# Placement of the true-logit dot products among the score tiles on the Vector engine, in a raw-Bass sampled-softmax loss

A Trainium2 kernel in raw Bass, reviewed for correctness before it was run.

## The reference

~~~python
import numpy as np
import jax
import jax.numpy as jnp
def _softmax(x, axis=-1):
    return jax.nn.softmax(x, axis=axis)
def _gelu(x):
    return jax.nn.gelu(x, approximate=True)
def _silu(x):
    return jax.nn.silu(x)
def _sigmoid(x):
    return jax.nn.sigmoid(x)
def _layernorm(x, axis=-1, eps=1e-05):
    m = jnp.mean(x, axis=axis, keepdims=True)
    v = jnp.var(x, axis=axis, keepdims=True)
    return (x - m) / jnp.sqrt(v + eps)
def _scatter_add(tgt, idx, src, axis=0):
    return tgt.at[idx].add(src)
def _segment_sum(src, seg, n):
    return jax.ops.segment_sum(src, seg, n)
kernel_name = 'mk_rec_standalone_d1_rec_r8_748985'
def setup_inputs(seed: int=0):
    np.random.seed(seed)
    _w = jnp.asarray
    def _rec_inputs():
        import jax
        import jax.numpy as jnp
        _rk = jax.random.key(seed)
        r_movie_id = jax.random.randint(jax.random.fold_in(_rk, 1), (2048, 1), 145, 999883, jnp.int32)
        r_target_movie_id = jax.random.randint(jax.random.fold_in(_rk, 2), (2048, 1), 238, 999973, jnp.int32)
        return (r_movie_id, r_target_movie_id)
    r_movie_id, r_target_movie_id = _rec_inputs()
    def _L0_rec_setup():
        import jax, jax.numpy as jnp
        import numpy as np
        VOCAB = 125000
        EMBED = 64
        BATCH = 1024
        NUM_SAMPLED = 1024
        NEG_INF = -1000000000.0
        def _log_uniform_expected_count(ids, num_sampled, range_max):
            idsf = ids.astype(jnp.float32)
            p = (jnp.log(idsf + 2.0) - jnp.log(idsf + 1.0)) / jnp.log(float(range_max) + 1.0)
            return -jnp.expm1(num_sampled * jnp.log1p(-p))
        key = jax.random.key(seed)
        k1, k2, k3, k4, k5, k6 = jax.random.split(key, 6)
        movie_id = jax.random.randint(k1, (BATCH, 1), 0, VOCAB, dtype=jnp.int32)
        target_movie_id = jax.random.randint(k2, (BATCH, 1), 0, VOCAB, dtype=jnp.int32)
        sampled_ids = jax.random.randint(k3, (NUM_SAMPLED,), 0, VOCAB, dtype=jnp.int32)
        front_emb = jax.random.normal(k4, (VOCAB, EMBED), dtype=jnp.float32) * 0.05
        after_emb = jax.random.normal(k5, (VOCAB, EMBED), dtype=jnp.float32) * 0.05
        after_bias = jax.random.normal(k6, (VOCAB,), dtype=jnp.float32) * 0.05
        return {'movie_id': movie_id, 'target_movie_id': target_movie_id, 'sampled_ids': sampled_ids, 'front_emb': front_emb, 'after_emb': after_emb, 'after_bias': after_bias}
    _L0_rec_all = _L0_rec_setup()
    _L0_rec_in = {k: v for k, v in _L0_rec_all.items() if k in ('sampled_ids', 'front_emb', 'after_emb', 'after_bias')}
    del _L0_rec_all
    return {'r_movie_id': r_movie_id, 'r_target_movie_id': r_target_movie_id, 'L0_rec_sampled_ids': _L0_rec_in['sampled_ids'], 'L0_rec_front_emb': _L0_rec_in['front_emb'], 'L0_rec_after_emb': _L0_rec_in['after_emb'], 'L0_rec_after_bias': _L0_rec_in['after_bias']}
def reference(r_movie_id, r_target_movie_id, L0_rec_sampled_ids, L0_rec_front_emb, L0_rec_after_emb, L0_rec_after_bias):
    import jax
    import jax.numpy as jnp
    def _L0_rec_ref(movie_id, target_movie_id, sampled_ids, front_emb, after_emb, after_bias):
        import jax, jax.numpy as jnp
        import numpy as np
        VOCAB = 125000
        EMBED = 64
        BATCH = 1024
        NUM_SAMPLED = 1024
        NEG_INF = -1000000000.0
        def _log_uniform_expected_count(ids, num_sampled, range_max):
            idsf = ids.astype(jnp.float32)
            p = (jnp.log(idsf + 2.0) - jnp.log(idsf + 1.0)) / jnp.log(float(range_max) + 1.0)
            return -jnp.expm1(num_sampled * jnp.log1p(-p))
        inputs = front_emb[movie_id[:, 0]]
        labels = target_movie_id[:, 0]
        true_w = after_emb[labels]
        true_b = after_bias[labels]
        samp_w = after_emb[sampled_ids]
        samp_b = after_bias[sampled_ids]
        true_logits = jnp.sum(inputs * true_w, axis=-1) + true_b
        sampled_logits = jnp.einsum('bd,sd->bs', inputs, samp_w) + samp_b
        true_logits = true_logits - jnp.log(_log_uniform_expected_count(labels, NUM_SAMPLED, VOCAB))
        sampled_logits = sampled_logits - jnp.log(_log_uniform_expected_count(sampled_ids, NUM_SAMPLED, VOCAB))[None, :]
        hits = sampled_ids[None, :] == labels[:, None]
        sampled_logits = jnp.where(hits, sampled_logits + NEG_INF, sampled_logits)
        logits = jnp.concatenate([true_logits[:, None], sampled_logits], axis=1)
        loss = jax.nn.logsumexp(logits, axis=1) - logits[:, 0]
        return loss
    y = _L0_rec_ref(r_movie_id, r_target_movie_id, L0_rec_sampled_ids, L0_rec_front_emb, L0_rec_after_emb, L0_rec_after_bias)
    return y
_drawn_inputs = setup_inputs
def setup_inputs(seed=0):
    import zlib
    import numpy as np
    out = dict(_drawn_inputs(seed))
    spreads = {}
    factors = {'L0_rec_front_emb': 8.0, 'L0_rec_after_emb': 8.0, 'L0_rec_after_bias': 7.005}
    for name, (base, spread) in spreads.items():
        noise = np.random.default_rng([zlib.crc32(name.encode()), seed]).standard_normal(out[name].shape)
        drawn = base * np.exp(spread * noise) if base else spread * noise
        out[name] = jnp.asarray(drawn.astype(out[name].dtype))
    for name, factor in factors.items():
        out[name] = (out[name] * factor).astype(out[name].dtype)
    return out
~~~

## The kernel before

This version deadlocked:

~~~text
DeadlockException: Deadlock detected!
simulate(): machine quiescent with 11 timeline(s) still parked — deadlock:
  core 0 I-499: parked on SemWait { wait: SyncWait { sync_type: semaphore, id: 138, ant_name: Some("shifted_ok"), wait_mode: sem_ge_imm, wait_value: Some(1), wait_reg: None }, receive_overhead_ns: 8 }
  core 0 I-501: parked on DeviceAcquire { device: Engine { engine: Activation, component: WAIT_STAGE }, role: OTHER, parts: DeviceParts { mask: 65535, mode: 0 } }
  core 0 I-55: parked on SemWait { wait: SyncWait { sync_type: semaphore, id: 142, ant_name: Some("loss_ok"), wait_mode: sem_ge_imm, wait_value: Some(1), wait_reg: None }, receive_overhead_ns: 0 }
  core 0 I-731: parked on SemWait { wait: SyncWait { sync_type: semaphore, id: 137, ant_name: Some("dot_ok"), wait_mode: sem_ge_imm, wait_value: Some(16), wait_reg: None }, receive_overhead_ns: 7 }
  core 0 I-733: parked on DeviceAcquire { device: Engine { engine: DVE, component: WAIT_STAGE }, role: OTHER, parts: DeviceParts { mask: 65535, mode: 0 } }
  core 0 I-735: parked on DeviceAcquire { device: Engine { engine: DVE, component: WAIT_STAGE }, role: OTHER, parts: DeviceParts { mask: 65535, mode: 0 } }
  core 0 I-736: parked on DeviceAcquire { device: Engine { engine: DVE, component: WAIT_STAGE }, role: OTHER, parts: DeviceParts { mask: 65535, mode: 0 } }
  core 0 I-738: parked on DeviceAcquire { device: Engine { engine: DVE, component: WAIT_STAGE }, role: OTHER, parts: DeviceParts { mask: 65535, mode: 0 } }
[cut]
~~~

~~~python
import math
import numpy as np
import concourse.bass as bass
from concourse import mybir
from concourse.alu_op_type import AluOpType as ALU
from contextlib import ExitStack
P = 128
VOCAB = 125000
EMBED = 64
AUG = EMBED + 1
SAMPLES = 1024
BATCH = 2048
SAMPLE_TILES = SAMPLES // P
TILES = BATCH // P
NEG_INF = -1e9
SLOTS = 3
X_GROUPS = [(0, 1), (1, 2)] + [(t, t + 2) for t in range(2, TILES, 2)]
ACT_MASKS = (0, 2, 4, 6, 8, 10, 12, 14, 15)
QUARTERS = 4
GROUP = 4
BANK = 512
CORR = SAMPLE_TILES + TILES
SQRT_HALF = 0.70710677
LOG_P = (0.070376836, -0.1151461, 0.116769984)
LOG_Q = (-0.12420141, 0.14249323, -0.16668057)
LOG_R = (0.20000714, -0.24999994, 0.3333333)
LN2_LOW, LN2_HIGH = -0.00021219444, 0.6933594
def log_uniform_loss(nc, ids, sample_row, front, after, out):
    f32, i32 = mybir.dt.float32, mybir.dt.int32
    ACT = mybir.ActivationFunctionType
    AX = mybir.AxisListType
    ctx = ExitStack()
    with ctx:
        def sb(name, shape, dt=f32):
            return ctx.enter_context(nc.sbuf_tensor(name, shape, dt))
        def sem(name):
            return ctx.enter_context(nc.semaphore(name))
        LAB = SAMPLE_TILES
        MOV = SAMPLE_TILES + TILES
        COLS = MOV + TILES
        id_cols = sb("id_cols", [P, COLS], i32)
        wrap = sb("wrap", [P, COLS])
        wrapped = sb("wrapped", [P, COLS])
        rows = sb("rows", [P, COLS], i32)
        label = sb("label", [P, TILES])
        neg_label = sb("neg_label", [P, TILES])
        sample_ids = sb("sample_ids", [P, SAMPLES], i32)
        ident = sb("ident", [P, P])
        big = sb("big", [P, 1])
        ln_big = sb("ln_big", [P, 1])
        w_rows = sb("w_rows", [P, SAMPLE_TILES, AUG])
        x_rows = sb("x_rows", [P, TILES, AUG])
        t_rows = sb("t_rows", [P, TILES, AUG])
        f32r = mybir.dt.float32r
        wT_high = sb("wT_high", [P, SAMPLES], f32r)
        wT_low = sb("wT_low", [P, SAMPLES], f32r)
        xT = sb("xT", [P, BATCH // P * P], f32r)
        b_cols = sb("b_cols", [P, SAMPLE_TILES])
        b_split = sb("b_split", [P, SAMPLE_TILES, 2], f32r)
        b_parts = sb("b_parts", [P, SAMPLES], f32r)
        ones = sb("ones", [P, P], f32r)
        masks = sb("masks", [P, TILES, SAMPLES])
        prod = sb("prod", [P, TILES, AUG])
        x12 = sb("x12", [P, 2 * CORR])
        expo = sb("expo", [P, 2 * CORR], i32)
        mant_i = sb("mant_i", [P, 2 * CORR], i32)
        small = sb("small", [P, 2 * CORR])
        expf = sb("expf", [P, 2 * CORR])
        mk = sb("mk", [P, 2 * CORR])
        r = sb("r", [P, 2 * CORR])
        r2 = sb("r2", [P, 2 * CORR])
        r3 = sb("r3", [P, 2 * CORR])
        pa = sb("pa", [P, 2 * CORR])
        pq = sb("pq", [P, 2 * CORR])
        pr = sb("pr", [P, 2 * CORR])
        half = sb("half", [P, 2 * CORR])
        logs = sb("logs", [P, 2 * CORR])
        diff = sb("diff", [P, CORR])
        tt = sb("tt", [P, CORR])
        ser = sb("ser", [P, CORR])
        et = sb("et", [P, CORR])
        quot = sb("quot", [P, CORR])
        sel = sb("sel", [P, CORR], i32)
        neg_id = sb("neg_id", [P, CORR])
        log_count = sb("log_count", [P, CORR])
        row_max = sb("row_max", [P, 2, TILES])
        sums = sb("sums", [P, TILES])
        dots = sb("dots", [P, TILES])
        top = sb("top", [P, TILES])
        shifted = sb("shifted", [P, 2, TILES])
        weights = sb("weights", [P, 2, TILES])
        total = sb("total", [P, TILES])
        log_total = sb("log_total", [P, TILES])
        loss = sb("loss", [P, TILES])
        psum = ctx.enter_context(nc.psum_tensor("psum", [P, 8, BANK], f32))
        def logits(t):
            return psum[:, 2 * (t % SLOTS):2 * (t % SLOTS) + 2, :].rearrange("p a n -> p (a n)")
        def x_bank(g):
            return 2 * SLOTS + g % 2
        def x_arrived(g):
            return sum(16 * (b - a) for a, b in X_GROUPS[g % 2:g + 1:2])
        def x_cols(g):
            a, b = X_GROUPS[g]
            return slice(a * P, b * P)
        ids_in = sem("ids_in")
        row_in = sem("row_in")
        rows_ok = sem("rows_ok")
        consts_ok = sem("consts_ok")
        ident_step = sem("ident_step")
        ident_ok = sem("ident_ok")
        labels_ok = sem("labels_ok")
        w_in = [sem(f"w_in{q}") for q in range(QUARTERS)]
        x_in = [sem(f"x_in{k}") for k in range(2)]
        t_in = [sem(f"t_in{k}") for k in range(GROUP)]
        step = sem("step")
        t_ready = sem("t_ready")
        et_ok = sem("et_ok")
        quot_ok = sem("quot_ok")
        log_count_ok = sem("log_count_ok")
        w_turned = sem("w_turned")
        wT_high_ok = sem("wT_high_ok")
        wT_low_ok = sem("wT_low_ok")
        b_split_ok = sem("b_split_ok")
        b_turned = sem("b_turned")
        b_parts_ok = sem("b_parts_ok")
        x_high_ok = sem("x_high_ok")
        x_turned = sem("x_turned")
        xT_ok = sem("xT_ok")
        logits_ok = sem("logits_ok")
        act_mask = sem("act_mask")
        act_square = sem("act_square")
        dve_mask = sem("dve_mask")
        max_ok = sem("max_ok")
        exp_ok = sem("exp_ok")
        dot_ok = sem("dot_ok")
        shifted_ok = sem("shifted_ok")
        weights_ok = sem("weights_ok")
        total_ok = sem("total_ok")
        log_ok = sem("log_ok")
        loss_ok = sem("loss_ok")
        out_ok = sem("out_ok")
        on_act = lambda t: t in ACT_MASKS
        act_masks = [t for t in range(TILES) if on_act(t)]
        dve_masks = [t for t in range(TILES) if not on_act(t)]
        block = ctx.enter_context(nc.Block())
        @block.sync
        def _(sp):
            sp.dma_start(id_cols[:, :], ids).then_inc(ids_in, 16)
            sp.dma_start(sample_ids[:, :], sample_row.rearrange("(a n) -> a n", a=1).to_broadcast([P, SAMPLES])).then_inc(row_in, 16)
            sp.wait_ge(loss_ok, 1)
            sp.dma_start(out.rearrange("(p t) -> p t", t=TILES), loss[:, :]).then_inc(out_ok, 16)
            sp.wait_ge(out_ok, 16)
        @block.gpsimd
        def _(pool):
            pool.memset(ident[:, :], 0.0).then_inc(ident_step, 1)
            pool.memset(x_rows[:, :, EMBED], 1.0).then_inc(consts_ok, 1)
            pool.memset(ones[:, :].bitcast(f32), 1.0).then_inc(consts_ok, 1)
            pool.memset(b_parts[:, :].bitcast(f32), 0.0).then_inc(consts_ok, 1)
            pool.wait_ge(ident_step, 1)
            pool.affine_select(out=ident[:, :], in_=ident[:, :], compare_op=ALU.not_equal, fill=1.0,
                               base=0, pattern=[[-1, P]], channel_multiplier=1).then_inc(ident_ok, 1)
            def gather(dst, table, col):
                return pool.indirect_dma_start(dst, None, table,
                                               bass.IndirectOffsetOnAxis(ap=rows[:, col:col + 1], axis=0))
            def x_group(g):
                if g >= 2:
                    pool.wait_ge(x_in[g % 2], x_arrived(g - 2))
                for t in range(*X_GROUPS[g]):
                    gather(x_rows[:, t, 0:EMBED], front, MOV + t).then_inc(x_in[g % 2], 16)
            def true_row(t):
                g, k = divmod(t, GROUP)
                if g:
                    pool.wait_ge(t_in[k], 16 * g)
                gather(t_rows[:, t, :], after, LAB + t).then_inc(t_in[k], 16)
            pool.wait_ge(rows_ok, 1)
            for j in range(SAMPLE_TILES):
                gather(w_rows[:, j, :], after, j).then_inc(w_in[j // 2], 16)
            for g in range(len(X_GROUPS)):
                x_group(g)
            for t in range(TILES):
                true_row(t)
        @block.tensor
        def _(pe):
            pe.wait_ge(ident_ok, 1)
            pe.wait_ge(consts_ok, 3)
            def turn_x(g):
                pe.wait_ge(x_in[g % 2], x_arrived(g))
                if g >= 2:
                    pe.wait_ge(xT_ok, g - 1)
                for i, t in enumerate(range(*X_GROUPS[g])):
                    m = nc.tensor.transpose(psum[0:EMBED, x_bank(g), i * P:(i + 1) * P], x_rows[:, t, 0:EMBED],
                                            ident[:, :])
                m.then_inc(x_turned, 1)
            def turn_w(q):
                pe.wait_ge(w_in[q], 32)
                for i in range(2):
                    m = nc.tensor.transpose(psum[0:EMBED, q, i * P:(i + 1) * P], w_rows[:, 2 * q + i, 0:EMBED],
                                            ident[:, :])
                m.then_inc(w_turned, 1)
            def turn_b(h):
                for i in range(4):
                    m = nc.tensor.transpose(psum[0:2, 4 + h, i * P:(i + 1) * P],
                                            b_split[:, 4 * h + i, :].bitcast(f32), ident[:, :])
                m.then_inc(b_turned, 1)
            def warm(n):
                for _ in range(n):
                    nc.tensor.matmul(psum[:, 7, :], ones[:, :], ones[:, 0:1].to_broadcast([P, BANK]), start=True, stop=True)
            for q in range(QUARTERS):
                turn_w(q)
                warm((2, 4, 4, 0)[q])
            pe.wait_ge(b_split_ok, 1)
            turn_b(0)
            turn_b(1)
            warm(1)
            turn_x(0)
            turn_x(1)
            def score(t):
                if t >= SLOTS:
                    pe.wait_ge(exp_ok, t - SLOTS + 1)
                for h in range(2):
                    part = slice(h * BANK, (h + 1) * BANK)
                    o = psum[:, 2 * (t % SLOTS) + h, :]
                    x = xT[:, t * P:(t + 1) * P]
                    nc.tensor.matmul(o, x, wT_high[:, part], start=True, stop=False)
                    nc.tensor.matmul(o, x, wT_low[:, part], start=False, stop=False)
                    m = nc.tensor.matmul(o, ones[:, :], b_parts[:, part], start=False, stop=True)
                m.then_inc(logits_ok, 1)
            pe.wait_ge(wT_low_ok, QUARTERS)
            pe.wait_ge(b_parts_ok, 2)
            for t in range(TILES):
                if t % 2 == 0 and 2 <= t < TILES - 2:
                    turn_x(t // 2 + 2)
                for g, (a, b) in enumerate(X_GROUPS):
                    if a == t:
                        pe.wait_ge(xT_ok, g + 1)
                score(t)
                if t == 0:
                    turn_x(2)
        @block.scalar
        def _(act):
            nc.scalar.preload_act_table_set("natural_log_exp_and_others")
            made = [0]
            def square(t):
                nc.scalar.activation(masks[:, t, :], sample_ids[:, :], ACT.Square,
                                     bias=neg_label[:, t:t + 1], scale=1.0).then_inc(act_square, 1)
            def hit(t):
                made[0] += 1
                act.wait_ge(act_square, made[0])
                nc.scalar.activation(masks[:, t, :], masks[:, t, :], ACT.Exp, bias=ln_big[:, 0:1],
                                     scale=-256.0).then_inc(act_mask, 1)
            act.wait_ge(consts_ok, 3)
            act.wait_ge(row_in, 16)
            act.wait_ge(labels_ok, 1)
            def copy_w(q):
                act.wait_ge(w_turned, q + 1)
                c = slice(2 * q * P, (2 * q + 2) * P)
                nc.scalar.copy(wT_high[0:EMBED, c], psum[0:EMBED, q, 0:2 * P])
                nc.scalar.copy(wT_high[EMBED:, c], psum[0:EMBED, q, 0:2 * P]).then_inc(wT_high_ok, 1)
            def copy_b(h):
                act.wait_ge(b_turned, h + 1)
                nc.scalar.copy(b_parts[0:2, h * BANK:(h + 1) * BANK], psum[0:2, 4 + h, :]).then_inc(b_parts_ok, 1)
            def negate_x(g):
                act.wait_ge(x_turned, g + 1)
                n = x_cols(g).stop - x_cols(g).start
                nc.scalar.mul(xT[0:EMBED, x_cols(g)], psum[0:EMBED, x_bank(g), 0:n], -1.0).then_inc(x_high_ok, 1)
            square(0)
            hit(0)
            square(2)
            copy_w(0)
            hit(2)
            act.wait_ge(t_ready, 1)
            nc.scalar.activation(et[:, :], tt[:, :], ACT.Exp, scale=-1.0).then_inc(et_ok, 1)
            copy_w(1)
            square(4)
            copy_w(2)
            act.wait_ge(quot_ok, 1)
            nc.scalar.activation(log_count[:, :], quot[:, :], ACT.Ln).then_inc(log_count_ok, 1)
            hit(4)
            copy_w(3)
            copy_b(0)
            copy_b(1)
            negate_x(0)
            negate_x(1)
            square(6)
            hit(6)
            negate_x(2)
            square(8)
            between = {0: (hit, 8), 1: (square, 10), 2: (hit, 10), 3: (square, 12), 4: (hit, 12), 5: (hit, 14), 6: (hit, 15)}
            behind = {4: (square, 14), 5: (square, 15)}
            def exps(t):
                act.wait_ge(max_ok, t + 1)
                nc.scalar.activation(logits(t), logits(t), ACT.Exp, bias=row_max[:, 0, t:t + 1], scale=-1.0,
                                     accum_out=sums[:, t:t + 1]).then_inc(exp_ok, 1)
            for u in range(TILES // 2):
                exps(2 * u)
                if u + 2 < TILES // 2:
                    negate_x(u + 3)
                if u in between:
                    make, t = between[u]
                    make(t)
                exps(2 * u + 1)
                if u in behind:
                    make, t = behind[u]
                    make(t)
            act.wait_ge(shifted_ok, 1)
            nc.scalar.activation(weights[:, :, :], shifted[:, :, :], ACT.Exp).then_inc(weights_ok, 1)
            act.wait_ge(total_ok, 1)
            nc.scalar.activation(log_total[:, :], total[:, :], ACT.Ln).then_inc(log_ok, 1)
        @block.vector
        def _(dve):
            done = [0]
            V = nc.vector
            def make_mask(t):
                V.scalar_tensor_tensor(masks[:, t, :], sample_ids[:, :], label[:, t:t + 1],
                                       big[:, 0:1].to_broadcast([P, SAMPLES]), ALU.is_equal,
                                       ALU.mult).then_inc(dve_mask, 1)
            def link(ins):
                done[0] += 1
                ins.then_inc(step, 1)
                dve.wait_ge(step, done[0])
            def lower_w(q):
                dve.wait_ge(wT_high_ok, q + 1)
                c = slice(2 * q * P, (2 * q + 2) * P)
                for half in (slice(0, EMBED), slice(EMBED, P)):
                    m = V.tensor_tensor(wT_low[half, c], psum[0:EMBED, q, 0:2 * P], wT_high[0:EMBED, c].bitcast(f32),
                                        ALU.subtract)
                m.then_inc(wT_low_ok, 1)
            def lower_x(g):
                dve.wait_ge(x_high_ok, g + 1)
                n = x_cols(g).stop - x_cols(g).start
                V.scalar_tensor_tensor(xT[EMBED:, x_cols(g)], psum[0:EMBED, x_bank(g), 0:n], -1.0,
                                       xT[0:EMBED, x_cols(g)].bitcast(f32), ALU.mult, ALU.subtract).then_inc(xT_ok, 1)
            dve.wait_ge(ids_in, 16)
            link(V.tensor_scalar(wrap[:, :], id_cols[:, :], 0.0, float(VOCAB), ALU.is_lt, ALU.mult))
            link(V.scalar_tensor_tensor(wrapped[:, :], id_cols[:, :], float(VOCAB - 1), wrap[:, :], ALU.min, ALU.add))
            V.tensor_scalar(rows[:, :], wrapped[:, :], 0.0, None, ALU.max).then_inc(rows_ok, 1)
            V.memset(big[:, :], -NEG_INF)
            V.memset(ln_big[:, :], math.log(-NEG_INF))
            V.tensor_scalar(label[:, :], id_cols[:, LAB:MOV], 1.0, None, ALU.mult)
            link(V.tensor_scalar(neg_label[:, :], id_cols[:, LAB:MOV], -1.0, None, ALU.mult))
            V.tensor_scalar(neg_id[:, :], id_cols[:, 0:CORR], 0.0, 3e38, ALU.min, ALU.mult).then_inc(labels_ok, 1)
            V.tensor_scalar(x12[:, 0:CORR], id_cols[:, 0:CORR], 1.0, None, ALU.add)
            link(V.tensor_scalar(x12[:, CORR:], id_cols[:, 0:CORR], 2.0, None, ALU.add))
            bits = x12[:, :].bitcast(i32)
            V.tensor_scalar(expo[:, :], bits, 23, None, ALU.logical_shift_right)
            link(V.tensor_scalar(mant_i[:, :], bits, 0x7fffff, 0x3f000000, ALU.bitwise_and, ALU.bitwise_or))
            m = mant_i[:, :].bitcast(f32)
            V.tensor_scalar(small[:, :], m, SQRT_HALF, None, ALU.is_lt)
            link(V.scalar_tensor_tensor(mk[:, :], m, SQRT_HALF, m, ALU.is_lt, ALU.mult))
            V.scalar_tensor_tensor(expf[:, :], expo[:, :], 126.0, small[:, :], ALU.subtract, ALU.subtract)
            link(V.scalar_tensor_tensor(r[:, :], m, 1.0, mk[:, :], ALU.subtract, ALU.add))
            V.tensor_scalar(pa[:, :], r[:, :], LOG_P[0], LOG_P[1], ALU.mult, ALU.add)
            V.tensor_scalar(pq[:, :], r[:, :], LOG_Q[0], LOG_Q[1], ALU.mult, ALU.add)
            V.tensor_scalar(pr[:, :], r[:, :], LOG_R[0], LOG_R[1], ALU.mult, ALU.add)
            link(V.tensor_tensor(r2[:, :], r[:, :], r[:, :], ALU.mult))
            V.tensor_tensor(pa[:, :], pa[:, :], r[:, :], ALU.mult)
            V.tensor_tensor(pq[:, :], pq[:, :], r[:, :], ALU.mult)
            V.tensor_tensor(pr[:, :], pr[:, :], r[:, :], ALU.mult)
            V.scalar_tensor_tensor(half[:, :], r2[:, :], -0.5, r[:, :], ALU.mult, ALU.add)
            link(V.tensor_tensor(r3[:, :], r2[:, :], r[:, :], ALU.mult))
            link(V.scalar_tensor_tensor(pa[:, :], pa[:, :], LOG_P[2], r3[:, :], ALU.add, ALU.mult))
            link(V.scalar_tensor_tensor(pa[:, :], pq[:, :], LOG_Q[2], pa[:, :], ALU.add, ALU.add))
            link(V.tensor_tensor(pa[:, :], pa[:, :], r3[:, :], ALU.mult))
            link(V.scalar_tensor_tensor(pa[:, :], pr[:, :], LOG_R[2], pa[:, :], ALU.add, ALU.add))
            link(V.tensor_tensor(pa[:, :], pa[:, :], r3[:, :], ALU.mult))
            link(V.scalar_tensor_tensor(pa[:, :], expf[:, :], LN2_LOW, pa[:, :], ALU.mult, ALU.add))
            link(V.tensor_tensor(half[:, :], half[:, :], pa[:, :], ALU.add))
            link(V.scalar_tensor_tensor(logs[:, :], expf[:, :], LN2_HIGH, half[:, :], ALU.mult, ALU.add))
            link(V.tensor_tensor(diff[:, :], logs[:, CORR:], logs[:, 0:CORR], ALU.subtract))
            log_range = math.log(VOCAB + 1.0)
            c = [SAMPLES / (n * log_range ** n) for n in range(1, 6)]
            link(V.tensor_scalar(tt[:, :], diff[:, :], c[4], c[3], ALU.mult, ALU.add))
            link(V.tensor_tensor(tt[:, :], tt[:, :], diff[:, :], ALU.mult))
            for n in (2, 1, 0):
                link(V.scalar_tensor_tensor(tt[:, :], tt[:, :], c[n], diff[:, :], ALU.add, ALU.mult))
            e = [(-1.0) ** n / math.factorial(n + 1) for n in range(7)]
            V.tensor_scalar(sel[:, :], tt[:, :], 0.5, None, ALU.is_lt).then_inc(t_ready, 1)
            link(V.tensor_scalar(ser[:, :], tt[:, :], e[6], e[5], ALU.mult, ALU.add))
            link(V.tensor_tensor(ser[:, :], ser[:, :], tt[:, :], ALU.mult))
            for n in (4, 3, 2, 1, 0):
                link(V.scalar_tensor_tensor(ser[:, :], ser[:, :], e[n], tt[:, :], ALU.add, ALU.mult))
            dve.wait_ge(et_ok, 1)
            link(V.tensor_scalar(quot[:, :], et[:, :], -1.0, 1.0, ALU.mult, ALU.add))
            link(V.copy_predicated(quot[:, :], sel[:, :], ser[:, :]))
            V.tensor_tensor(quot[:, :], quot[:, :], neg_id[:, :], ALU.add).then_inc(quot_ok, 1)
            def split_b():
                for q in range(QUARTERS):
                    dve.wait_ge(w_in[q], 32)
                dve.wait_ge(log_count_ok, 1)
                link(V.tensor_tensor(b_cols[:, :], log_count[:, 0:SAMPLE_TILES], w_rows[:, :, EMBED], ALU.subtract))
                link(V.tensor_copy(b_split[:, :, 0], b_cols[:, :]))
                V.tensor_tensor(b_split[:, :, 1], b_cols[:, :], b_split[:, :, 0].bitcast(f32), ALU.subtract).then_inc(b_split_ok, 1)
            lower_w(0)
            lower_w(1)
            split_b()
            lower_w(2)
            lower_w(3)
            dve.wait_ge(row_in, 16)
            make_mask(dve_masks[0])
            lower_x(0)
            lower_x(1)
            make_mask(dve_masks[1])
            def top_logit(t):
                dve.wait_ge(logits_ok, t + 1)
                if on_act(t):
                    dve.wait_ge(act_mask, act_masks.index(t) + 1)
                else:
                    dve.wait_ge(dve_mask, dve_masks.index(t) + 1)
                V.tensor_tensor_reduce(out=logits(t), in0=logits(t), in1=masks[:, t, :],
                                       scale=1.0, scalar=3e38, op0=ALU.add, op1=ALU.min,
                                       accum_out=row_max[:, 0, t:t + 1]).then_inc(max_ok, 1)
            def dot(t):
                g, k = divmod(t, GROUP)
                dve.wait_ge(x_in[(t // 2 + 1) % 2], x_arrived(t // 2 + 1))
                dve.wait_ge(t_in[k], 16 * (g + 1))
                V.tensor_tensor_reduce(out=prod[:, t, :], in0=x_rows[:, t, :], in1=t_rows[:, t, :],
                                       scale=1.0, scalar=0.0, op0=ALU.mult, op1=ALU.add,
                                       accum_out=dots[:, t:t + 1]).then_inc(dot_ok, 1)
            dots_at = {8: 1, 9: 2, 10: 2, 11: 2, 12: 2, 13: 2, 14: 2, 15: 2}
            dots_done = 0
            dve.wait_ge(consts_ok, 3)
            for t in range(TILES):
                top_logit(t)
                if t % 2 and t // 2 + 2 < TILES // 2:
                    lower_x(t // 2 + 3)
                if t == 0:
                    lower_x(2)
                if t % 2 == 0 and t // 2 + 2 < len(dve_masks):
                    make_mask(dve_masks[t // 2 + 2])
                for _ in range(dots_at.get(t, 0)):
                    dot(dots_done)
                    dots_done += 1
            dve.wait_ge(dot_ok, TILES)
            link(V.tensor_tensor(row_max[:, 1, :], log_count[:, SAMPLE_TILES:], dots[:, :], ALU.subtract))
            link(V.tensor_tensor(top[:, :], row_max[:, 0, :], row_max[:, 1, :], ALU.min))
            V.tensor_tensor(shifted[:, 0, :], top[:, :], row_max[:, 0, :], ALU.subtract)
            V.tensor_tensor(shifted[:, 1, :], top[:, :], row_max[:, 1, :], ALU.subtract).then_inc(shifted_ok, 1)
            dve.wait_ge(weights_ok, 1)
            dve.wait_ge(exp_ok, TILES)
            link(V.tensor_tensor(total[:, :], sums[:, :], weights[:, 0, :], ALU.mult))
            V.tensor_tensor(total[:, :], total[:, :], weights[:, 1, :], ALU.add).then_inc(total_ok, 1)
            dve.wait_ge(log_ok, 1)
            V.tensor_tensor(loss[:, :], log_total[:, :], shifted[:, 1, :], ALU.subtract).then_inc(loss_ok, 1)
def kernel(**inputs):
    import concourse.bacc as bacc
    from concourse.bass_utils import run_bass_kernel_spmd as run
    nc = bacc.Bacc("TRN2", target_bir_lowering=False, num_devices=1)
    got = {k: np.asarray(v) for k, v in inputs.items()}
    sampled = got["L0_rec_sampled_ids"]
    arrays = {
        "ids": np.concatenate([sampled.reshape(SAMPLE_TILES, P).T, got["r_target_movie_id"].reshape(P, TILES),
                               got["r_movie_id"].reshape(P, TILES)], axis=1),
        "sample_row": sampled,
        "front": got["L0_rec_front_emb"],
        "after": np.concatenate([got["L0_rec_after_emb"], got["L0_rec_after_bias"].reshape(VOCAB, 1)], axis=1),
    }
    arrays = {k: np.ascontiguousarray(a) for k, a in arrays.items()}
    args = [nc.dram_tensor(k, a.shape, mybir.dt.from_np(a.dtype), kind="ExternalInput").ap()
            for k, a in arrays.items()]
    out = nc.dram_tensor("out", (BATCH,), mybir.dt.float32, kind="ExternalOutput").ap()
    log_uniform_loss(nc, *args, out)
    return run(nc, [arrays], core_ids=[0]).results[0]["out"]
~~~

## The change

The kernel computes a sampled-softmax loss for 2048 rows against 1024 samples. It gathers embedding rows, builds split-precision f32r operands, scores 16 row tiles through three two-bank PSUM slots, and merges the sampled log-sum-exp with the true logit. The 16 true-logit dot products are fitted between score tiles on the Vector engine through the `dots_at` table. The edit redistributes the last entries: four dots go behind tile 14 and one behind tile 15, so that the work fills time in which the Vector engine would otherwise wait.

~~~diff
--- before.py
+++ after.py
@@ -415,9 +415,9 @@
                 dve.wait_ge(t_in[k], 16 * (g + 1))
                 V.tensor_tensor_reduce(out=prod[:, t, :], in0=x_rows[:, t, :], in1=t_rows[:, t, :],
                                        scale=1.0, scalar=0.0, op0=ALU.mult, op1=ALU.add,
                                        accum_out=dots[:, t:t + 1]).then_inc(dot_ok, 1)
-            dots_at = {8: 1, 9: 2, 10: 2, 11: 2, 12: 2, 13: 2, 14: 2, 15: 2}
+            dots_at = {8: 1, 9: 2, 10: 2, 11: 2, 12: 2, 13: 2, 14: 4, 15: 1}
             dots_done = 0
             dve.wait_ge(consts_ok, 3)
             for t in range(TILES):
                 top_logit(t)
~~~

## The check

The check is the build for the chip, then a run in the instruction-level simulator with its race detector on. The run must end, and the outputs must be finite and agree with the reference within bounds. The ways it can end:

A. it passes
B. a data race: two accesses to the same memory (SBUF, PSUM or DRAM) that nothing orders, a PSUM bank conflict among them
C. a semaphore race: a wait that different increments can meet, or an increment or clear that is not ordered with a wait and can change what the wait sees
D. deadlock or hang: instructions wait on each other for ever, whether the build finds the cycle, the simulator stops, or the run times out
E. NaN or inf turns up in an output or on the way
F. wrong values: finite, but they differ from the reference by more than the check allows
G. a read of memory that was never written or still holds another tile's data, or an access out of bounds
H. the build refuses the kernel: no space, an operand or instruction that the hardware rules do not allow, or a check of the builder such as low-precision accumulation
I. the chip stops the program with an error

## The review, before the run

**Dot count, the place the change touches.** The tail waits with `dve.wait_ge(dot_ok, TILES)`, which needs 16. Each `dot` adds one.
- Old table: 1 + 7·2 = 15, which explains the earlier stall.
- New table: 1 at tile 8, 2 each at tiles 9 to 13 (11 so far), 4 at tile 14 (15), 1 at tile 15 (16).
- `dots_done` runs 0 to 15, so every column of `dots` is written and no index passes 15.

**Waits inside the dots.**
- `x_arrived(t // 2 + 1)` is the right group for t ≥ 1. Tiles 14 and 15 use group 8 on `x_in[0]`, with 16 + 4·32 = 144, which is exactly what Pool issues.
- `dot(0)` waits on `x_in[1]`, although row 0 arrives on `x_in[0]`. It is ordered all the same: `lower_x(0)` waited for `x_high_ok`, ACT for `x_turned`, and PE for `x_in[0]`.
- `t_in[k]` goes to 16·(g+1), at most 64. Pool waits for the previous increment before it reuses a semaphore, so no two DMAs blur a count.
- Column 64 of `x_rows` comes from Pool, and `dve.wait_ge(consts_ok, 3)` covers it.

**Could four dots before `top_logit(15)` close a cycle?** They need only gathers, and Pool waits only on gathers, `rows_ok` and its own memset step. ACT's `exps(15)` is merely later. `top_logit(15)` needs `hit(15)`, the ninth `act_mask`. ACT issues it after `exps(12)`, which needs `max_ok` ≥ 13. No cycle.

**PSUM.**
- Slot reuse: `pe.wait_ge(exp_ok, t - SLOTS + 1)` follows the last reader of the slot.
- Banks 0–3 (w) and 4–5 (b) are released by `wT_low_ok` = 4 and `b_parts_ok` = 2 before `score(0)`.
- Banks 6 and 7 are guarded by `xT_ok` ≥ g − 1. The `warm` writes to bank 7 precede `turn_x(1)` on the same engine.
- Each half of a score is its own bank with `start=True`, so no accumulation group clears another's bits.

**Masks.** Nine on ACT and seven on DVE, each made before the tile that uses it. `act_square` and `made` advance in step.

**The tail, which the stalled version never reached.**
- `dot_ok` = 16 comes from the last DVE instruction before the wait, so all of `row_max[:, 0, :]` and `dots` are complete.
- `log_count` was waited for in `split_b`.
- `row_max[:, 1, :]` and `top` are linked. `shifted_ok` sits on the second `shifted` write.
- `weights_ok` and `exp_ok` ≥ 16 precede the read of `weights` and `sums`. The first `total` is linked before its update.
- `log_ok`, `loss_ok` and `out_ok` close the chain. Every ACT wait has its one increment.

**Values.** PSUM holds −x·w + log_count − bias, and its minimum is −max. `exps` forms exp(l − max). The tail forms max·exp rescaling plus the true term, then log_total − (true − M), which is the reference loss. The output `(p t)` matches the `(P, TILES)` reshape of the ids. Samples are column-major in `ids` and match the transposed order of `b_parts`. Ids above the vocabulary are clamped for the gather but kept raw for the counts, as in the reference.

**Least trusted.** The log difference for labels near 1e6. The true difference is about 1e-6, while one fp32 step at ln ≈ 13.8 is 9.5e-7. One step of disagreement would move a loss by several tenths, and a zero difference would give Ln(0). The code follows a fixed polynomial and rounding order, linking each dependent step, apparently to reproduce the reference's own rounding. The edit leaves it alone, but the stalled run never compared outputs.

The stalled run built and parked only behind `dot_ok`, which also speaks for the earlier operands and orderings.

Chances: A 0.88, B 0.02, C 0.01, D 0.015, E 0.01, F 0.05, G 0.005, H 0.005, I 0.005.

Forecast: A

## The result

The version passed the check.

## Why

**The dot count.** The Vector tail opens with `dve.wait_ge(dot_ok, TILES)`, which needs 16, and only `dot` increments that semaphore, once per call. The old table issued 1 + 7·2 = 15 dots. The new one issues 1 at tile 8, ten over tiles 9 to 13, four at tile 14 and one at tile 15, which makes 16.

The earlier try decides this point. In code order the Vector stream holds the dots, then the `dot_ok` wait, then the `shifted_ok` increment, and later the `loss_ok` increment. The tool text shows an instruction parked on `dot_ok` with `wait_value: Some(16)`, for which the code's only waiter is the Vector engine. A second was parked on `shifted_ok`, for which the code's waiter is ACT and whose increment lies behind that wait, and a third on `loss_ok`, for which the code's waiter is SP. The edit changes one line, and the run now ends. A total of 17 would fail the other way: `dot(16)` would index past the 16 tiles of `x_rows` (not run).

**Four dots ahead of `top_logit(15)`.** Each dot waits for gathers only:
- `dve.wait_ge(x_in[(t // 2 + 1) % 2], x_arrived(t // 2 + 1))` asks for at most 9 tiles · 16 = 144, the total that Pool issues on `x_in[0]`.
- `dve.wait_ge(t_in[k], 16 * (g + 1))` asks for at most 64, the total on each `t_in`.

Pool waits only for `rows_ok`, its own memset step and earlier gathers, so nothing that the dots wait for lies behind tile 15. `top_logit(15)` also needs the ninth `act_mask`. ACT issues `hit(15)` after `exps(12)`, and that activation needs `max_ok` at 13. The dots delay `exps(15)` but close no cycle.

**Row 0.** `dot(0)` waits on `x_in[1]`, while row 0 arrives on `x_in[0]`. The chain `x_in[0]` to PE, `x_turned` to ACT and `x_high_ok` to `lower_x(0)` already orders it, because `lower_x(0)` stands before the loop on the Vector engine. The wait on `t_in[0]` is a second ordering, because Pool waits for `x_in[0]` in `x_group(2)` before it issues the gather of `true_row(0)`.

**Slots and banks.** `pe.wait_ge(exp_ok, t - SLOTS + 1)` keeps PE out of a slot until the exponentials that last used it are done. For g ≥ 2, `turn_x(g)` waits for `xT_ok` at g − 1, so group g − 2 has been read from its bank. A threshold one lower on `exp_ok` would let PE write a bank still being read (not run). The `xT_ok` wait in `turn_x` repeats a count that PE has already waited for ahead of an earlier `score`, so those waits cover the bank as well.

**The tail and the values.** `log_count` was waited for in `split_b`. The steps that feed one another are linked or ordered through a semaphore, and `weights_ok`, `total_ok` and `log_ok` each receive one increment. PSUM holds the negated logits, so the minimum is the negated maximum. `exps` forms exp(l − max), and the tail rescales by `weights` and subtracts the true term. The stalled run never reached the comparison, so the pass is the first evidence shown for these values.

**What is not settled.** The pass gives no error margin. For labels near 1e6 the difference of two logs is about one fp32 step at that size. The linked polynomial agreed within the bound, but which part of its rounding order is necessary is not run. Nothing shown gives a time, so any gain from four dots at tile 14 is not run either.

## On a chip

The ScalarE page of the Trainium skill measures the chip's exp at up to 165 ULP from exact in [1, 2); nothing shown says whether the simulator's `Exp` and `Ln` reproduce the chip's tables, so the margin of the loss on hardware is open. No chip run is shown.

## The review in hindsight

The review was right, and two steps decided it. First it counted the table, "Old table: 1 + 7·2 = 15" against the new 16, which explained the printed stall and showed its cause removed. Then it asked whether the four dots placed before `top_logit(15)` could wait for something behind that tile, and found that "They need only gathers".

It also walked the tail, which the stalled run had never executed. That mattered, because clearing a stall exposes code that the stalled run does not vouch for.

The place it trusted least, the log difference for labels near 1e6, held within the check's bound. Leaving a small chance on F was reasonable, since no earlier comparison of outputs was shown. The pass shows no real flaw in the review.

## What to carry to other kernels

When a schedule table drives a counted semaphore, sum the table over every trip and compare the sum with the wait: here 15 against 16 stalled, and 16 against 16 ran. When work moves ahead of another wait on the same engine, list what the moved work waits for and confirm that none of it lies, directly or through another engine, behind the point it now delays. After a stall is cleared, review the code beyond the old stopping point as new, because the stalled run has not exercised it.
